# A change to a kernel

A Trainium2 kernel in raw Bass. Each change is traced through the code before it is run; then its result is given, and at the end why.

## The inputs

From the reference program:

~~~python
kernel_name = 'mk_lm_tower_d1_tok_ids512_r4_312ec1'
~~~

The reference program's inputs, by name, type and shape:

~~~text
x: int32 [128, 128]
L0_tok_pos_table: float32 [512, 128]
L0_tok_nest_table: float32 [16, 128]
L0_tok_seg_table: float32 [8, 128]
L0_tok_W: float32 [384, 128]
L0_attn_wq: float32 [128, 8, 64]
L0_attn_bq: float32 [8, 64]
L0_attn_wk: float32 [128, 8, 64]
L0_attn_bk: float32 [8, 64]
L0_attn_wv: float32 [128, 8, 64]
L0_attn_bv: float32 [8, 64]
L0_attn_wo: float32 [8, 64, 128]
L0_attn_bo: float32 [128]
L0_ffn_router_w: float32 [8, 128]
L0_ffn_router_b: float32 [8]
L0_ffn_fc1_w: float32 [8, 512, 128]
L0_ffn_fc1_b: float32 [8, 512]
L0_ffn_fc2_w: float32 [8, 128, 256]
L0_ffn_fc2_b: float32 [8, 128]
~~~

## The kernel

This version passes the check below. Parts that the changes do not touch are left out, as marked.

~~~python
import numpy as np
import concourse.bass as bass
from concourse import mybir
from concourse.alu_op_type import AluOpType as ALU
from contextlib import ExitStack
S = 128
D = 128
HEADS, HD = 8, 64
PAIRS = HEADS // 2
NEST, SEG = 16, 8
PARTS = 3
CODES = PARTS * (NEST + SEG)
EXPERTS, HID = 8, 256
D2 = D + EXPERTS
FC1 = 2 * HID
GB = 4
OB = 2 * GB
BLK = 256
PART = D + 2
ROW = 2 * PART
TOKEN, BASE, TARGET = D + 1, PART, ROW - 1
WEIGHT = (ROW - 2, D)
GOES_TO = (TARGET, TOKEN)
W1ROW = 2 * FC1 + 4
TOPK = 2
LISTS = TOPK * EXPERTS
XBUFS = 8
WBUFS = 4
NEG_INF = -10000000000.0
HUGE = 3.0e38
EPS = 1e-5
LEAD = 64
SW_LEAD = 16
PER_SEQUENCE = ("project", "probsT", "mix", "scale1")
def octet_steps(octets_done):
    steps = []
    def late(*step):
        if step[1] + octets_done * (OB if step[0] in PER_SEQUENCE else 2) >= 0:
            steps.append(step)
    for k in range(OB):
        half, n = k // GB, k % GB
        steps.append(("scores", k))
        steps.append(("query", half + 1, n))
        late("scale1", k - 1)
        steps.append(("max", k))
        steps.append(("value", half + 1, n))
        steps.append(("key", half + 1, n))
        if n == 0:
            steps.append(("embed", half + 2))
        elif n == 1:
            steps.append(("embed_r", half + 2))
        elif n == 2:
            steps.append(("normT", half + 2))
        elif n == 3:
            late("route_ranks", half - 2)
        late("probsT", k - 1)
        late("project", k - 2)
        steps.append(("exp", k, 0))
        late("mix", k - 1)
        if n == 0:
            steps.append(("stats", half + 2))
            late("route_rows", half - 3)
        elif n == 1:
            steps.append(("norm", half + 2))
            late("route_top", half - 2)
        elif n == 2:
            steps.append(("xlo", half + 2))
            late("route_choose", half - 2)
            late("route_norm", half - 1)
        elif n == 3:
            steps.append(("onehot", half + 3))
            late("route_scale", half - 1)
            late("route_weight", half - 2)
        steps.append(("scale0", k))
        if n == 0:
            steps.append(("rstd", half + 2))
            late("scatter", half - 3, 0, GB)
        elif n == 1:
            late("scatter", half - 3, GB, TOPK * GB)
        elif n == 2:
            late("route_rstd", half - 1)
        elif n == 3:
            steps.append(("residual", half + 1))
        if octets_done == 0:
            steps.extend(("pad", n) for n in ((2 * k, 2 * k + 1) if k < GB else (GB + k,)))
            steps.append(("w1_hi", k))
        if octets_done == 1:
            steps.append(("w1_lo", k))
        steps.append(("exp", k, 1))
    return steps
FINAL = (
# ... lines 92 to 101 left out
    steps = []
# ... lines 103 to 107 left out
        if k < GB:
            steps += [("value", 1, k), ("key", 1, k)]
        steps += [("probsT", k - 1), ("project", k - 2), ("exp", k, 0), ("mix", k - 1)]
        steps += [*FINAL[k][0], ("scale0", k), *FINAL[k][1], ("exp", k, 1)]
    steps += [("scale1", OB - 1), ("probsT", OB - 1), ("project", OB - 2), ("mix", OB - 1), ("project", OB - 1)]
    steps += [(w, 1) for w in ("route_norm", "route_rstd", "route_logits", "route_top", "route_choose", "route_ranks",
                               "route_apply", "route_weight", "route_rows")]
    return steps + [("scatter", 1, 0, 4), ("scatter", 0, 4, 8), ("scatter", 1, 4, 8)]
def first_steps():
    steps = [("split", 0)] + [(w, 0) for w in ("onehot", "embed", "embed_r", "stats", "rstd")] + [("onehot", 1)]
    steps += [("norm", 0), ("normT", 0), ("embed", 1), ("embed_r", 1), ("xlo", 0), ("bias", 0)]
    behind = ((("stats", 1), ("rstd", 1)), (("norm", 1), ("normT", 1)), (("xlo", 1),), (("onehot", 2), ("residual", 0)))
    for n in range(PAIRS):
        steps += [(w, 0, n) for w in ("query", "value", "key")] + [*behind[n]]
    return steps
def build(nc, a, out, codes_dram, xs, spare, nseq):
    F32, F32R, BF16, I32 = mybir.dt.float32, mybir.dt.float32r, mybir.dt.bfloat16, mybir.dt.int32
    ACT = mybir.ActivationFunctionType
    AX = mybir.AxisListType.X
# ... lines 127 to 129 left out
    NT = nseq * S
    PH = NT // BLK + EXPERTS
    R = NT + BLK
    PR = EXPERTS * (R + BLK)
    TRASH = LISTS + EXPERTS
    ctx = ExitStack()
    with ctx:
        def sb(name, shape, dt=F32):
            return ctx.enter_context(nc.sbuf_tensor(name, shape, dt))
        def sem(name):
            return ctx.enter_context(nc.semaphore(name))
        led = []
        def led_sem(name):
            s = sem(name)
            led.append(s)
            return s
# ... lines 146 to 154 left out
        w_hi = sb("w_hi", [128, 3, HEADS * HD], F32R)
        w_lo = sb("w_lo", [128, 3, HEADS * HD], F32R)
        bias_qk = sb("bias_qk", [128, 2, PAIRS])
        bias_q8 = sb("bias_q8", [128, PAIRS])
        bias_vT = sb("bias_vT", [128, PAIRS])
        bias_v = sb("bias_v", [128, PAIRS, S])
# ... lines 161 to 163 left out
        onehot = sb("onehot", [CODES, GB * S], BF16)
        h = [sb(f"h{i}", [S, GB, D2]) for i in range(2)]
        stats = sb("stats", [S, GB, 6]); moments = sb("moments", [S, GB, 2])
# ... lines 167 to 174 left out
        def scratch(room, parts, cols, dt=F32):
            at = taken[room]
            n = cols // 2 if dt == BF16 else cols
            taken[room] += n
            t = v[room][0:parts].rearrange("p a b -> p (a b)")[:, at:at + n]
            return t if dt == F32 else t.bitcast(dt)
# ... lines 181 to 186 left out
        w_raw = qT[0][:, 0:3]
        centre = scratch(1, 128, 128); w_embT = scratch(1, 128, 3 * D); w_oT = scratch(1, 128, HEADS * HD)
        bias_oT = scratch(1, 128, 1); bias_oTs = scratch(1, 128, S)
# ... lines 190 to 231 left out
        y = [t[:].rearrange("p a b -> p (a b)")[:, m * ROW:(m + 1) * ROW].rearrange("p (r c) -> p r c", r=2)
             for t in (*probs, masked[0]) for m in range(HEADS * S // ROW)][0:XBUFS]
        x3_hi = [xT_hi[0][:, 0:BLK], xT_hi[1][:, 0:BLK]]; x3_lo = [xT_lo[0][:, 0:BLK], xT_lo[1][:, 0:BLK]]
        gate = [masked[1][:, 4 * i:4 * i + 4].rearrange("p (a b) s -> p a (b s)", a=2) for i in range(2)]
        actT = [probsT[:, 4 * i:4 * i + 4].rearrange("p (a b) s -> p a (b s)", a=2) for i in range(2)]
        ps = ctx.enter_context(nc.psum_tensor("ps", [128, 8, 512], F32))
        SCORES, PROBST, MIX, QUERY, KEY, VALUE = 0, 2, 4, 5, 6, 7
        s_const = sem("s_const"); s_x = sem("s_x"); s_w = sem("s_w"); s_wqkv = sem("s_wqkv"); s_codes = sem("s_codes")
        s_codes_out = sem("s_codes_out"); s_pads = sem("s_pads"); s_pads_out = sem("s_pads_out"); s_pool = sem("s_pool"); s_dve = sem("s_dve"); s_table_ps = sem("s_table_ps")
        s_table = sem("s_table"); s_whi = sem("s_whi"); s_wlo = sem("s_wlo"); s_bias_v = sem("s_bias_v"); s_wr = sem("s_wr"); s_bo = sem("s_bo"); s_br = sem("s_br"); s_codes_more = sem("s_codes_more"); act_in = sem("act_in"); s_centre = sem("s_centre"); s_wc_ps = sem("s_wc_ps"); s_wc = sem("s_wc"); s_ext_ps = sem("s_ext_ps"); s_ext = sem("s_ext"); s_bias_o_ps = sem("s_bias_o_ps"); s_bias_o = sem("s_bias_o")
        codes_in = [led_sem("codes_in0"), led_sem("codes_in1")]
        onehot_ready = led_sem("onehot_ready"); embed_full = led_sem("embed_full"); embedded = led_sem("embedded")
        moments_ready = led_sem("moments_ready"); normed_ready = led_sem("normed_ready"); normT_full = led_sem("normT_full")
        xhi_ready = led_sem("xhi_ready"); xlo_ready = led_sem("xlo_ready")
        qk_full = led_sem("qk_full"); qk_ready = led_sem("qk_ready"); v_full = led_sem("v_full"); v_ready = led_sem("v_ready")
        scores_full = led_sem("scores_full"); masked_ready = led_sem("masked_ready"); max_ready = led_sem("max_ready")
        probs_ready = led_sem("probs_ready"); pTa_full = led_sem("pTa_full"); pTb_full = led_sem("pTb_full")
        pTa_ready = led_sem("pTa_ready"); pTb_ready = led_sem("pTb_ready"); mix_full = led_sem("mix_full")
        mixT_ready = led_sem("mixT_ready")
# ... lines 251 to 278 left out
        s_w1 = sem("s_w1"); s_w2 = sem("s_w2"); s_b1 = sem("s_b1"); s_w1hi = sem("s_w1hi"); s_w1lo = sem("s_w1lo"); s_wrT = sem("s_wrT"); b2_ready = led_sem("b2_ready"); based = led_sem("based")
        s_zero = sem("s_zero"); wait_carried = sem("wait_carried"); s_trash = sem("s_trash")
        block = ctx.enter_context(nc.Block())
        xs_parts = xs[1].rearrange("n (a c) -> (n a) c", a=2)
        def bank_of(kind, G, opening):
            if not opening:
                return VALUE
            return {"embed": (SCORES, PROBST), "embed_r": (SCORES + 1, PROBST + 1), "normT": (VALUE, MIX)}[kind][G]
        def carry_wait(eng):
            eng.sem_inc(wait_carried, 1)
        XB, H1, H2, YB = [0, 7], [1, 3], [2, 4], [5, 6]
        @block.sync
        def _(sp):
            sp.dma_start(x_raw[:], a["x"]).then_inc(s_x, 16)
            sp.dma_start(w_router[:], a["wr"]).then_inc(s_wr, 16)
            sp.dma_start(w_embT[:], a["w_embT"]).then_inc(s_wrT, 16)
            sp.dma_start(w_oT[:], a["woT"]).then_inc(s_wrT, 16)
# ... lines 296 to 298 left out
            sp.dma_start(segT[:], a["segT"]).then_inc(s_w, 16)
            sp.dma_start(bias_oT[:], a["boT"]).then_inc(s_bo, 16)
            for n, w in enumerate(("wq", "wk", "wv")):
                sp.dma_start(w_raw[:, n], a[w]).then_inc(s_wqkv, 16)
            sp.dma_start(bias_qk[:, 0], a["bq"]).then_inc(s_wqkv, 16)
            sp.dma_start(bias_qk[:, 1], a["bk"]).then_inc(s_wqkv, 16)
            sp.dma_start(bias_vT[:], a["bv"]).then_inc(s_wqkv, 16)
            sp.dma_start(bias_o[:, 0:D], a["bo"].broadcast_to([128, D])).then_inc(s_wqkv, 16)
            sp.dma_start(w_o[:, :, 0:D], a["wo"].rearrange("(c p) n -> p c n", c=PAIRS)).then_inc(s_wqkv, 16)
            sp.dma_start(bias_r[:], a["br"].broadcast_to([S, EXPERTS])).then_inc(s_br, 16)
            sp.wait_ge(s_codes, 2)
            cd = codes_dram.rearrange("k (b s) -> b k s", s=S)
            sp.dma_start(cd[0:nseq], codes_sb[:]).then_inc(s_codes_out, 16)
            sp.wait_ge(s_codes_out, 16)
            def load_codes(G, par):
                sp.wait_ge(onehot_ready, LEAD + G - 1)
                sp.dma_start(code_rows[par][0:PARTS * NEST], codes_dram[0:1, bass.ds(G * GB * S, GB * S)].broadcast_to([PARTS * NEST, GB * S])).then_inc(codes_in[par], 16)
                sp.dma_start(code_rows[par][PARTS * NEST:CODES], codes_dram[1:2, bass.ds(G * GB * S, GB * S)].broadcast_to([PARTS * SEG, GB * S])).then_inc(codes_in[par], 16)
            def pad_pair(n):
# ... lines 318 to 330 left out
            def octet(o, steps):
                for st in steps:
# ... lines 333 to 338 left out
                    if st[0] == "route_norm":
                        G = 2 * o + st[1]
# ... lines 341 to 345 left out
            def load_rows(k, i, j):
                sp.wait_ge(added[j], SW_LEAD + 32 * i)
                carry_wait(sp)
                first = sp.value_load(table[0:1, bass.ds(XBUFS * i + j, 1)], min_val=0, max_val=PR - BLK)
                sp.dma_start(xt[j], xs[k][bass.ds(first, BLK)].rearrange("(p r) c -> p r c", r=2)).then_inc(xt_in[j], 16)
            def load_part(i, j, part):
                if part == 0:
                    sp.wait_ge(added[j], SW_LEAD + 32 * i)
                    carry_wait(sp)
                first = sp.value_load(table[0:1, XBUFS * i + j:XBUFS * i + j + 1], min_val=0, max_val=PR - BLK)
                cols = slice(part * PART, (part + 1) * PART)
                rows = xs[1][bass.ds(first, BLK)].rearrange("(p r) c -> p r c", r=2)
                sp.dma_start(xt[j][:, :, cols], rows[:, :, cols]).then_inc((xt_in, base_in)[part][j], 16)
            load_codes(0, 0)
            load_codes(1, 1)
            sp.dma_start(cd[nseq:nseq + 2 * OB], codes_sb[0:2 * OB]).then_inc(s_codes_more, 16)
            load_codes(2, 0)
            sp.dma_start(w1_parts[:, :, FC1:2 * FC1].bitcast(F32), a["w1"].rearrange("p (e c) -> p e c", e=EXPERTS)).then_inc(s_w1, 16)
            sp.dma_start(w1_parts[:, :, 2 * FC1:W1ROW].bitcast(F32), a["b1"].rearrange("p (e c) -> p e c", e=EXPERTS)).then_inc(s_b1, 16)
            sp.dma_start(w2[:], a["w2"]).then_inc(s_w2, 16)
            sp.dma_start(b2_all[:], a["b2"].broadcast_to([S, EXPERTS * D])).then_inc(s_w2, 16)
            sp.wait_ge(s_codes_more, 16)
            for o in range(2):
                octet(o, octet_steps(o))
# ... lines 370 to 391 left out
        def _(pool):
            own = [0]
            def link(ins):
                own[0] += 1
                ins.then_inc(p_own, 1)
                pool.wait_ge(p_own, own[0])
            pool.iota(small[:, 0:1], pattern=[[0, 1]], base=0, channel_multiplier=1,
                      allow_small_or_imprecise_dtypes=True).then_inc(s_const, 1)
            link(pool.memset(ident[:], 0.0))
            link(pool.affine_select(out=ident[:], in_=ident[:], compare_op=ALU.not_equal, fill=1.0, base=0,
                                    pattern=[[-1, 128]], channel_multiplier=1))
            pool.tensor_scalar(centre[:], ident[:], -1.0 / D, None, ALU.add).then_inc(s_centre, 1)
            link(pool.memset(bias_o[:, D:D2], 0.0))
            link(pool.memset(causal[:], HUGE))
# ... lines 406 to 420 left out
            link(pool.memset(tiles_9[:], 0.0))
            link(pool.memset(tab_zero[:], 0.0))
            link(pool.memset(tab_e7[:], 0.0))
            for n in range(XBUFS):
                link(pool.memset(powers[:, n:n + 1], float(EXPERTS ** n)))
            link(pool.memset(pad_rows[:], 0.0))
            link(pool.iota(normed2[1][:, :, TOKEN:TOKEN + 1].bitcast(I32), pattern=[[S, GB], [0, 1]], base=-GB * S, channel_multiplier=1))
            pool.memset(zeros[:], 0.0).then_inc(s_zero, 1)
            pool.memset(minus_half[:], -0.5).then_inc(s_pool, 1)
            def step(o, st):
                kind, i = st[0], st[1]
                if kind == "rstd":
                    G = 2 * o + i
                    pool.wait_ge(moments_ready, LEAD + G + 1)
                    pool.wait_ge(normed_ready, LEAD + G)
                    carry_wait(pool)
                    pool.tensor_scalar(var_eps[:], moments[:, :, 1], EPS, None, ALU.add).then_inc(var_ready, 1)
                    pool.wait_ge(var_ready, LEAD + G + 1)
                    pool.tensor_tensor(rstd[:], var_eps[:], minus_half[:], ALU.pow).then_inc(rstd_ready, 1)
                elif kind == "route_rstd":
                    G = 2 * o + i
# ... lines 442 to 447 left out
                elif kind in ("route_scale", "route_apply"):
                    G = 2 * o + i
# ... lines 450 to 464 left out
                    b, par = OB * o + i, i % 2
                    pool.wait_ge(inv0_ready, LEAD + b + 1)
                    carry_wait(pool)
                    pool.tensor_tensor(probs[par][:, 0:4], probs[par][:, 0:4], inv_sums[par][:, 0:4].unsqueeze(2).broadcast_to([S, 4, S]),
                                       ALU.mult).then_inc(scaled0, 1)
                elif kind == "w1_lo":
                    pool.wait_ge(s_w1hi, i + 1)
                    pool.tensor_tensor(w1_parts[:, i, FC1:2 * FC1], w1_parts[:, i, FC1:2 * FC1].bitcast(F32),
                                       w1_parts[:, i, 0:FC1].bitcast(F32), ALU.subtract).then_inc(s_w1lo, 1)
                elif kind == "split":
                    pool.wait_ge(s_whi, 2)
                    pool.tensor_tensor(w_lo[:], w_raw[:], w_hi[:].bitcast(F32), ALU.subtract).then_inc(s_wlo, 1)
                elif kind == "residual":
                    G = 2 * o + i
                    pool.wait_ge(embedded, LEAD + G + 1)
                    pool.wait_ge(embedded_r, LEAD + G + 1)
                    pool.wait_ge(h2_ready, LEAD + GB * (G - 1))
                    pool.tensor_tensor(residual[i % 2][:], h[i % 2][:], bias_o[:].unsqueeze(1).broadcast_to([S, GB, D2]),
                                       ALU.add).then_inc(residual_ready, 1)
                elif kind == "route_ranks":
                    G = 2 * o + i
                    pool.wait_ge(ranks_ready, LEAD + G + 1)
                    pool.wait_ge(filled_next, LEAD + G)
                    carry_wait(pool)
                    for j in range(GB):
                        pool.tensor_tensor(filled[:, j + 1], filled[:, j], ranks[:, 1, :, j], ALU.add).then_inc(filled_step, 1)
# ... lines 491 to 508 left out
            pool.wait_ge(s_zero, 1)
            for n, s in enumerate([*scattered[0], *scattered[1], *added]):
                pool.dma_start(spare[n:n + 1], zeros[0:1]).then_inc(s, SW_LEAD)
            pool.wait_ge(s_pool, 1)
            pool.tensor_copy(filled[:, 0], region[:]).then_inc(filled_start, 1)
            pool.wait_ge(filled_start, LEAD + 1)
            for st in first_steps():
                if st[0] == "residual":
                    pool.wait_ge(s_bias_o, 1)
                step(0, st)
            for o in range(2):
                for st in octet_steps(o):
                    step(o, st)
            with pool.Fori(2, octets - 1) as o:
                for st in octet_steps(2):
                    step(o, st)
            steps = final_steps()
            n = steps.index(("route_ranks", 1)) + 1
            for st in steps[:n]:
# ... lines 528 to 542 left out
        def _(act):
            for s in led[0::2]:
                act.sem_inc(s, LEAD)
            act.wait_ge(s_const, 1)
            nc.scalar.copy(table_in[0:CODES], small[:, 0:1]).then_inc(act_in, 1)
            act.wait_ge(s_wc_ps, 1)
            nc.scalar.copy(w_c[:], ps[:, KEY, 0:EXPERTS]).then_inc(s_wc, 1)
            act.wait_ge(s_ext_ps, 1)
            act.wait_ge(s_w, 16 * 4)
            nc.scalar.copy(w_emb[:, :, D:D2], ps[:, KEY, EXPERTS:4 * EXPERTS].rearrange("p (c e) -> p c e", c=3)).then_inc(s_ext, 1)
            nc.scalar.copy(w_o[:, :, D:D2], ps[:, KEY, 4 * EXPERTS:8 * EXPERTS].rearrange("p (c e) -> p c e", c=PAIRS)).then_inc(s_ext, 1)
            act.wait_ge(s_wqkv, 16 * 8)
            nc.scalar.mul(bias_q8[:], bias_qk[:, 0], HD ** -0.5).then_inc(s_whi, 1)
            nc.scalar.copy(w_hi[:], w_raw[:]).then_inc(s_whi, 1)
            act.wait_ge(s_zero, 1)
            def halve(n, z):
                act.wait_ge(x3T_full, LEAD + n + 1)
                act.wait_ge(h2_full, LEAD + n - 1)
                nc.scalar.copy(x3_hi[z], ps[:, XB[z], 0:BLK]).then_inc(x3hi_ready, 1)
            def weights(n, j, e):
                act.wait_ge(actT_ready, LEAD + 2 * (n - WBUFS + 1))
                carry_wait(act)
                act.dma_start(w1_now[j % WBUFS][:].bitcast(F32), w1_parts[:, bass.ds(e, 1)].bitcast(F32).rearrange("p a c -> p (a c)")).then_inc(w1_in[j % WBUFS], 16)
                act.wait_ge(y_ready, LEAD + n - XBUFS + 1)
                nc.scalar.copy(b2_now[j][:], b2_all[:, bass.ds(e * D, D)]).then_inc(b2_ready, 1)
            def block_of(n, j, experts, last=False, ahead=True):
                z = j % 2
                act.wait_ge(h1_full, LEAD + n + 1)
                act.wait_ge(actT_ready, LEAD + 2 * (n - 1))
                for f in range(2):
                    nc.scalar.activation(gate[z][:, f], ps[:, H1[z], f * BLK:(f + 1) * BLK], ACT.Silu,
                                         bias=b1_now[j % WBUFS][:, f:f + 1]).then_inc(gate_ready, 1)
                if ahead:
                    weights(n + WBUFS - 1, (j + WBUFS - 1) % XBUFS, (experts >> (3 * j)) & (EXPERTS - 1))
                if not last:
                    halve(n + 2, z)
            def step(o, st, opening=False):
                kind, i = st[0], st[1]
                if kind == "normT":
                    G, par = 2 * o + i, i % 2
                    act.wait_ge(normT_full, LEAD + G + 1)
                    act.wait_ge(v_full, LEAD + GB * (G - 1))
                    act.wait_ge(qk_full, LEAD + 2 * PAIRS * (G - 1))
                    nc.scalar.copy(xT_hi[par][:], ps[:, bank_of("normT", G, opening)]).then_inc(xhi_ready, 1)
                elif kind in ("query", "key"):
                    G, par, pair = 2 * o + i, i % 2, st[2]
                    n = 2 * pair + (kind == "key")
                    act.wait_ge(qk_full, LEAD + 2 * PAIRS * G + n + 1)
                    if n == 0:
                        act.wait_ge(scores_full, LEAD + GB * (G - 1))
                    if kind == "query":
                        nc.scalar.activation(qT[par][:, pair], ps[:, QUERY], ACT.Identity, bias=bias_q8[:, pair:pair + 1],
                                             scale=HD ** -0.5).then_inc(qk_ready, 1)
                    else:
                        nc.scalar.activation(kT[par][:, pair], ps[:, KEY], ACT.Identity, bias=bias_qk[:, 1, pair:pair + 1],
                                             scale=1.0).then_inc(qk_ready, 1)
                elif kind == "value":
                    G, par, j = 2 * o + i, i % 2, st[2]
                    act.wait_ge(v_full, LEAD + GB * G + j + 1)
                    act.wait_ge(mix_full, LEAD + GB * (G - 2) + j + 1)
                    nc.scalar.copy(v[par][:, j], ps[:, VALUE]).then_inc(v_ready, 1)
                elif kind == "exp":
                    b, par, half = OB * o + i, i % 2, st[2]
                    if half == 0:
                        act.wait_ge(max_ready, LEAD + b + 1)
                        act.wait_ge(pTb_full, LEAD + b - 1)
                    for n in range(half * PAIRS, (half + 1) * PAIRS):
                        ins = nc.scalar.activation(probs[par][:, n], masked[par][:, n], ACT.Exp, bias=neg_max[par][:, n:n + 1],
                                                   scale=1.0, accum_out=sums[par][:, n:n + 1])
                    ins.then_inc(probs_ready if half else exp0_ready, 1)
                elif kind == "probsT":
                    b = OB * o + i
                    act.wait_ge(pTa_full, LEAD + b + 1)
                    act.wait_ge(mix_full, LEAD + b)
                    nc.scalar.copy(probsT[:, 0:4], ps[:, PROBST]).then_inc(pTa_ready, 1)
                elif kind == "route_ranks":
                    G = 2 * o + i
                    act.wait_ge(gap_ready, LEAD + G + 1)
                    act.wait_ge(weight1_ready, LEAD + G)
                    nc.scalar.activation(gap_exp[:], gap[:], ACT.Exp).then_inc(gap_exp_ready, 1)
                elif kind == "w1_hi":
                    act.wait_ge(s_w1, 16)
                    nc.scalar.copy(w1_parts[:, i, 0:FC1], w1_parts[:, i, FC1:2 * FC1].bitcast(F32)).then_inc(s_w1hi, 1)
                elif kind == "mix":
                    b = OB * o + i
                    act.wait_ge(mix_full, LEAD + b + 1)
                    act.wait_ge(project_full, LEAD + b)
                    nc.scalar.copy(mixedT[:], ps[:, MIX]).then_inc(mixT_ready, 1)
# ... lines 631 to 650 left out
            def experts_of(i):
                return act.value_load(table_p[0:1, bass.ds(i, 1)], min_val=0, max_val=EXPERTS ** XBUFS - 1)
# ... lines 653 to 665 left out
        def _(dve):
            own = [0]
            def link(ins):
                own[0] += 1
                ins.then_inc(s_dve, 1)
                dve.wait_ge(s_dve, own[0])
            V = nc.vector
# ... lines 673 to 695 left out
            link(V.tensor_copy(part_code[:], p))
            link(V.memset(acc, 0.0))
            for edge, code_step, part_step in ((NEST, -NEST, 1), (2 * NEST, -NEST, 1), (n3, -NEST, -2),
                                               (n3 + SEG, -SEG, 1), (n3 + 2 * SEG, -SEG, 1)):
                link(V.tensor_scalar(cmp_, p, float(edge), None, ALU.is_ge))
                link(V.scalar_tensor_tensor(part_code[:], cmp_, float(code_step), part_code[:], ALU.mult, ALU.add))
                link(V.scalar_tensor_tensor(acc, cmp_, float(part_step), acc, ALU.mult, ALU.add))
            for n in range(PARTS):
                link(V.tensor_scalar(part_mask[:, n:n + 1], acc, float(n), None, ALU.is_equal))
            dve.wait_ge(s_table_ps, 1)
            link(V.tensor_copy(pos_emb[:], ps[:, VALUE, 0:D2]))
            link(V.tensor_copy(t_full[:], ps[0:CODES, VALUE, D2:2 * D2]))
            link(V.tensor_copy(t_hi[:], t_full[:]))
            link(V.tensor_tensor(t_rest[:], t_full[:], t_hi[:], ALU.subtract))
            link(V.tensor_copy(t_mid[:], t_rest[:]))
            link(V.tensor_tensor(t_rest2[:], t_rest[:], t_mid[:], ALU.subtract))
            link(V.tensor_copy(t_lo[:], t_rest2[:]))
            link(V.tensor_scalar(t_acc[:], t_hi[:], part_mask[:, 0:1], None, ALU.mult))
            link(V.scalar_tensor_tensor(t_acc[:], t_mid[:], part_mask[:, 1:2], t_acc[:], ALU.mult, ALU.add))
            V.scalar_tensor_tensor(code_table[:], t_lo[:], part_mask[:, 2:3], t_acc[:], ALU.mult, ALU.add).then_inc(s_table, 1)
            dve.wait_ge(s_bo, 16)
            V.tensor_copy(bias_oTs[:], bias_oT[:].broadcast_to([128, S])).then_inc(s_wc, 1)
            dve.wait_ge(s_wqkv, 16 * 8)
            V.tensor_copy(bias_v[:], bias_vT[:].unsqueeze(2).broadcast_to([128, PAIRS, S])).then_inc(s_bias_v, 1)
            dve.wait_ge(s_table, 1)
            dve.wait_ge(s_pool, 1)
            def step(o, st, opening=False):
                kind, i = st[0], st[1]
                G, b, par = 2 * o + i, OB * o + i, i % 2
                if kind == "onehot":
                    dve.wait_ge(codes_in[par], LEAD + 16 * (G - par + 2))
                    dve.wait_ge(embed_r_full, LEAD + G)
                    V.tensor_scalar(onehot[:], code_rows[par][:], part_code[:], None, ALU.is_equal).then_inc(onehot_ready, 1)
                elif kind == "embed":
                    dve.wait_ge(embed_full, LEAD + G + 1)
                    dve.wait_ge(residual_ready, LEAD + G - 1)
                    V.tensor_tensor(h[par][:, :, 0:D], ps[:, bank_of(kind, G, opening)].rearrange("p (j d) -> p j d", j=GB),
                                    pos_emb[:, 0:D].unsqueeze(1).broadcast_to([S, GB, D]), ALU.add).then_inc(embedded, 1)
                elif kind == "embed_r":
                    dve.wait_ge(embed_r_full, LEAD + G + 1)
                    V.tensor_tensor(h[par][:, :, D:D2], ps[:, bank_of(kind, G, opening), 0:GB * EXPERTS].rearrange("p (j e) -> p j e", j=GB),
                                    pos_emb[:, D:D2].unsqueeze(1).broadcast_to([S, GB, EXPERTS]), ALU.add).then_inc(embedded_r, 1)
                elif kind == "stats":
                    dve.wait_ge(embedded, LEAD + G + 1)
                    dve.wait_ge(normed_ready, LEAD + G)
                    for j in range(GB):
                        ins = V.bn_stats(stats[:, j], h[par][:, j, 0:D])
# ... lines 743 to 746 left out
                        ins = V.bn_aggr(moments[:, j], stats[:, j])
                    ins.then_inc(moments_ready, 1)
                elif kind == "norm":
                    dve.wait_ge(rstd_ready, LEAD + G + 1)
                    dve.wait_ge(normT_full, LEAD + G)
                    for j in range(GB):
                        ins = V.tensor_scalar(normed[:, j], h[par][:, j, 0:D], moments[:, j, 0:1], rstd[:, j:j + 1],
                                              ALU.subtract, ALU.mult)
                    ins.then_inc(normed_ready, 1)
                elif kind == "bias":
                    dve.wait_ge(s_bias_o_ps, 1)
                    V.tensor_tensor(bias_o[:], ps[:, MIX, 0:D2], bias_o[:], ALU.add).then_inc(s_bias_o, 1)
                elif kind == "xlo":
                    dve.wait_ge(xhi_ready, LEAD + G + 1)
                    V.tensor_tensor(xT_lo[par][:], ps[:, bank_of("normT", G, opening)], xT_hi[par][:].bitcast(F32), ALU.subtract).then_inc(xlo_ready, 1)
                elif kind == "scores":
                    dve.wait_ge(scores_full, LEAD + b + 1)
                    dve.wait_ge(probs_ready, LEAD + b - 1)
                    V.tensor_tensor(masked[par][:], ps[:, SCORES:SCORES + 2].rearrange("p a (n k) -> p (a n) k", n=4),
                                    causal[:].unsqueeze(1).broadcast_to([S, HEADS, S]), ALU.min).then_inc(masked_ready, 1)
                elif kind == "max":
                    dve.wait_ge(masked_ready, LEAD + b + 1)
                    V.tensor_reduce(neg_max[par][:], masked[par][:], AX, ALU.max, negate=True).then_inc(max_ready, 1)
                elif kind == "probsT":
                    dve.wait_ge(pTb_full, LEAD + b + 1)
# ... lines 772 to 826 left out
                elif kind == "route_choose":
                    dve.wait_ge(gap_exp_ready, LEAD + G)
                    V.tensor_tensor(gap[:], top[:, :, 1], top[:, :, 0], ALU.subtract).then_inc(gap_ready, 1)
                    dve.wait_ge(top_at_ready, LEAD + G + 1)
                    dve.wait_ge(chosen_ready, LEAD + 2 * G)
# ... lines 832 to 860 left out
            def raw_logits(G, par):
                dve.wait_ge(rstd2_ready, LEAD + G + 1)
                V.tensor_tensor(raw[:], h2[par][:, :, D:D2], rstd2[:].unsqueeze(2).broadcast_to([S, GB, EXPERTS]), ALU.mult).then_inc(raw_ready, 1)
            def apply_norm(o, i, par):
                for k in range(TOPK):
                    dve.wait_ge(scattered[par][k], SW_LEAD + 16 * GB * (o + (i - par) // 2))
                for j in range(GB):
                    ins = V.tensor_scalar(normed2[par][:, j, 0:D], h2[par][:, j, 0:D], moments2[:, j, 0:1], rstd2[:, j:j + 1],
                                          ALU.subtract, ALU.mult)
                ins.then_inc(normed2_ready, 1)
            def add_bias(G):
                dve.wait_ge(raw_ready, LEAD + G + 1)
                dve.wait_ge(top_at_ready, LEAD + G)
                V.tensor_tensor(logits[:], raw[:],
                                bias_r[:].unsqueeze(1).broadcast_to([S, GB, EXPERTS]), ALU.add).then_inc(logits_ready, 1)
            def group_turn(o, i):
                return o + (0 if i >= 0 else -1)
            table_steps = [0]
            def link_table(ins):
                table_steps[0] += 1
                ins.then_inc(table_own, 1)
                dve.wait_ge(table_own, LEAD + table_steps[0])
            def count_blocks():
                dve.wait_ge(ends_ready, LEAD + 1)
                link_table(V.tensor_copy(ends_f[:, :, 0:EXPERTS], ends[:].rearrange("p (k e) -> p k e", k=TOPK)))
                link_table(V.tensor_tensor(tiles_f[:], ends_f[:, :, 0:EXPERTS], region[0:1], ALU.subtract))
                link_table(V.tensor_scalar(tiles_i[:], tiles_f[:], float(BLK - 1), None, ALU.add))
                link_table(V.tensor_scalar(tiles_i[:], tiles_i[:], 8, None, ALU.logical_shift_right))
                link_table(V.tensor_copy(tiles_9[:, :, 0:EXPERTS], tiles_i[:]))
                link_table(V.scalar_tensor_tensor(origin[:], tiles_9[:], float(-BLK), ends_f[:], ALU.mult, ALU.add))
                link_table(V.tensor_tensor(apart[:], origin[:, :, 1:EXPERTS + 1], ends_f[:, :, 0:EXPERTS], ALU.subtract))
# ... lines 892 to 907 left out
            def rest(n, z):
                dve.wait_ge(x3hi_ready, LEAD + n + 1)
                V.tensor_tensor(x3_lo[z], ps[:, XB[z], 0:BLK], x3_hi[z].bitcast(F32), ALU.subtract).then_inc(x3lo_ready, 1)
            def give(k, i, j):
                dve.wait_ge(fc2_full, LEAD + XBUFS * i + j + 1)
                dve.wait_ge(added[j], SW_LEAD + 32 * i)
                dve.wait_ge(based, LEAD + XBUFS * i + j + 1)
                for r in range(2):
                    ins = V.scalar_tensor_tensor(y[j][:, r, 0:D], ps[:, YB[j % 2], r * D:(r + 1) * D], xt[j][:, r, WEIGHT[k]:WEIGHT[k] + 1],
                                                 xt[j][:, r, BASE:BASE + D], ALU.mult, ALU.add)
                ins.then_inc(y_ready, 1)
            def base(k, i, j, apart=False):
                dve.wait_ge(xt_in[j], LEAD + 16 * (i + 1))
                if apart:
                    dve.wait_ge(base_in[j], LEAD + 16)
                dve.wait_ge(b2_ready, LEAD + XBUFS * i + j + 1)
                for r in range(2):
                    ins = V.scalar_tensor_tensor(xt[j][:, r, BASE:BASE + D], b2_now[j][:], xt[j][:, r, WEIGHT[k]:WEIGHT[k] + 1],
                                                 xt[j][:, r, BASE:BASE + D], ALU.mult, ALU.add)
                ins.then_inc(based, 1)
            def block_of(n, j):
                z = j % 2
                dve.wait_ge(h2_full, LEAD + n + 1)
                dve.wait_ge(fc2_full, LEAD + n - 1)
                for f in range(2):
                    dve.wait_ge(gate_ready, LEAD + 2 * n + f + 1)
                    V.scalar_tensor_tensor(actT[z][:, f], ps[:, H2[z], f * BLK:(f + 1) * BLK], b1_now[j % WBUFS][:, 2 + f:3 + f], gate[z][:, f],
                                           ALU.add, ALU.mult).then_inc(actT_ready, 1)
            for st in first_steps():
                step(0, st, opening=True)
            dve.wait_ge(s_br, 16)
            for o in range(2):
                for st in octet_steps(o):
# ... lines 941 to 948 left out
            turns = PH // XBUFS
            def turn(k, i, before, first=False, last=False):
                apart = first and k > 0
                for j in range(XBUFS):
# ... lines 953 to 970 left out
            for k in range(TOPK):
                turn(k, k * turns, None, first=True)
                with dve.Fori(k * turns + 1, (k + 1) * turns - 1) as i:
                    turn(k, i, i - 1)
                turn(k, (k + 1) * turns - 1, (k + 1) * turns - 2, last=(k == TOPK - 1))
                give(k, (k + 1) * turns - 1, XBUFS - 1)
        @block.tensor
        def _(pe):
            T = nc.tensor
            for s in led[1::2]:
                pe.sem_inc(s, LEAD)
            pe.wait_ge(s_centre, 1)
            pe.wait_ge(s_wr, 16)
            T.matmul(ps[:, KEY, 0:EXPERTS], centre[:], w_router[:], start=True, stop=True).then_inc(s_wc_ps, 1)
            pe.wait_ge(s_wc, 1)
            pe.wait_ge(s_wrT, 32)
            for c in range(3):
                T.matmul(ps[:, KEY, (1 + c) * EXPERTS:(2 + c) * EXPERTS], w_embT[:, c * 128:(c + 1) * 128], w_c[:], start=True, stop=True)
            for c in range(PAIRS):
                ins = T.matmul(ps[:, KEY, (4 + c) * EXPERTS:(5 + c) * EXPERTS], w_oT[:, c * 128:(c + 1) * 128], w_c[:], start=True, stop=True)
            ins.then_inc(s_ext_ps, 1)
            pe.wait_ge(s_w, 16 * 4)
            pe.wait_ge(s_ext, 1)
            T.matmul(ps[:, VALUE, 0:D2], posT[:], w_emb[:, 0], start=True, stop=True, skip_group_check=True)
            T.matmul(ps[0:CODES, VALUE, D2:2 * D2], nestT[:], w_emb[:, 1], start=False, stop=False, skip_group_check=True)
            T.matmul(ps[0:CODES, VALUE, D2:2 * D2], segT[:], w_emb[:, 2], start=False, stop=True, skip_group_check=True).then_inc(s_table_ps, 1)
            pe.wait_ge(s_bias_v, 1)
            pe.wait_ge(s_ext, 2)
            pe.wait_ge(s_wc, 2)
            for n in range(PAIRS):
                T.matmul(ps[:, MIX, 0:D2], bias_v[:, n], w_o[:, n], start=(n == 0), stop=False)
            T.matmul(ps[:, MIX, D:D2], bias_oTs[:], w_c[:], start=False, stop=True).then_inc(s_bias_o_ps, 1)
            pe.wait_ge(s_table, 1)
            pe.wait_ge(s_pool, 1)
            def three(dst, w_hi_, w_lo_, x_hi_, x_lo_):
                T.matmul(dst, w_hi_, x_hi_, start=True, stop=False)
                T.matmul(dst, w_hi_, x_lo_, start=False, stop=False)
                return T.matmul(dst, w_lo_, x_hi_, start=False, stop=True)
            def step(o, st, opening=False, final=False):
                kind, i = st[0], st[1]
                G, b, par = 2 * o + i, OB * o + i, i % 2
                if kind == "embed":
# ... lines 1013 to 1028 left out
                elif kind == "normT":
# ... lines 1030 to 1032 left out
                    elif G == 1:
                        pe.wait_ge(s_bias_o, 1)
                    pe.wait_ge(embedded_r, LEAD + G + 1)
                    pe.wait_ge(normed_ready, LEAD + G + 1)
                    for j in range(GB):
                        ins = T.transpose(ps[:, bank, j * S:(j + 1) * S], normed[:, j], ident[:])
                    ins.then_inc(normT_full, 1)
                elif kind == "query":
# ... lines 1041 to 1046 left out
                    cols = slice(pair * 128, (pair + 1) * 128)
                    three(ps[:, QUERY], w_hi[:, 0, cols], w_lo[:, 0, cols], xT_hi[par][:], xT_lo[par][:]).then_inc(qk_full, 1)
                elif kind == "key":
                    pair = st[2]
                    pe.wait_ge(qk_ready, LEAD + 2 * PAIRS * G + 2 * pair)
                    cols = slice(pair * 128, (pair + 1) * 128)
                    three(ps[:, KEY], w_hi[:, 1, cols], w_lo[:, 1, cols], xT_hi[par][:], xT_lo[par][:]).then_inc(qk_full, 1)
                elif kind == "value":
                    j = st[2]
# ... lines 1056 to 1068 left out
                    cols = slice(j * S, (j + 1) * S)
                    three(ps[:, VALUE], xT_hi[par][:, cols], xT_lo[par][:, cols], w_hi[:, 2], w_lo[:, 2]).then_inc(v_full, 1)
                elif kind == "scores":
                    j, gp = i % GB, (i // GB) % 2
# ... lines 1073 to 1129 left out
            def rows_in(n, i, j):
                z = j % 2
                pe.wait_ge(xt_in[j], LEAD + 16 * (i + 1))
                pe.wait_ge(x3lo_ready, LEAD + n - 1)
                for r in range(2):
                    ins = T.transpose(ps[:, XB[z], r * S:(r + 1) * S], xt[j][:, r, 0:D], ident[:])
                ins.then_inc(x3T_full, 1)
            def fc1(i, j, side):
                z, bank, full = j % 2, (H1, H2)[side], (h1_full, h2_full)[side]
                for f in range(2):
                    cols = slice(side * HID + f * 128, side * HID + (f + 1) * 128)
                    lows = slice(FC1 + side * HID + f * 128, FC1 + side * HID + (f + 1) * 128)
                    ins = three(ps[:, bank[z], f * BLK:(f + 1) * BLK], w1_now[j % WBUFS][:, cols], w1_now[j % WBUFS][:, lows],
                                x3_hi[z], x3_lo[z])
                ins.then_inc(full, 1)
            def fc2(n, j, e):
                z = j % 2
                pe.wait_ge(actT_ready, LEAD + 2 * (n + 1))
                pe.wait_ge(y_ready, LEAD + n - 1)
                for r in range(2):
                    for half in range(2):
                        ins = T.matmul(ps[:, YB[z], r * D:(r + 1) * D], actT[z][:, half, r * S:(r + 1) * S],
                                       w2[:, bass.ds(e * 2 * D + half * D, D)], start=(half == 0), stop=(half == 1))
                ins.then_inc(fc2_full, 1)
# ... lines 1154 to 1196 left out
def kernel(**i):
# ... lines 1198 to 1219 left out
    a = {k: nc.dram_tensor("in_" + k, v.shape, mybir.dt.from_np(v.dtype), kind="ExternalInput").ap() for k, v in laid.items()}
    tokens = nseq * S
    out = nc.dram_tensor("out_h", (tokens + (LISTS + EXPERTS) * BLK, D), mybir.dt.float32, kind="ExternalOutput").ap()
    xs = [nc.dram_tensor(f"xs{k}", (EXPERTS * (tokens + 2 * BLK) + k * (LISTS + EXPERTS) * BLK, ROW), mybir.dt.float32, kind="Internal").ap()
          for k in range(TOPK)]
    spare = nc.dram_tensor("spare", (2 * TOPK + XBUFS, D), mybir.dt.float32, kind="Internal").ap()
    codes = nc.dram_tensor("codes", (2, (nseq + 2 * OB) * S), mybir.dt.bfloat16, kind="Internal").ap()
# ... lines 1227 to 1230 left out
~~~

## The check

Each version is built for the chip and then run in the instruction-level simulator with its race detector on. The run must end, and the outputs must be finite and agree with the reference within bounds. A version can fail by a data race, a semaphore race, a deadlock, NaN or inf, wrong values, a read of memory that it has not written, or a refusal by the build. The simulator fills memory that was never written with NaN and refuses most reads of bytes that still belong to an earlier tile.

## Change 1, to the kernel above

~~~diff
--- before.py
+++ after.py
@@ -114,7 +114,7 @@
                                "route_apply", "route_weight", "route_rows")]
     return steps + [("scatter", 1, 0, 4), ("scatter", 0, 4, 8), ("scatter", 1, 4, 8)]
 def first_steps():
-    steps = [("split", 0)] + [(w, 0) for w in ("onehot", "embed", "embed_r", "stats", "rstd")] + [("onehot", 1)]
+    steps = [(w, 0) for w in ("onehot", "split", "embed", "embed_r", "stats", "rstd")] + [("onehot", 1)]
     steps += [("norm", 0), ("normT", 0), ("embed", 1), ("embed_r", 1), ("xlo", 0), ("bias", 0)]
     behind = ((("stats", 1), ("rstd", 1)), (("norm", 1), ("normT", 1)), (("xlo", 1),), (("onehot", 2), ("residual", 0)))
     for n in range(PAIRS):
@@ -238,7 +238,7 @@
         SCORES, PROBST, MIX, QUERY, KEY, VALUE = 0, 2, 4, 5, 6, 7
         s_const = sem("s_const"); s_x = sem("s_x"); s_w = sem("s_w"); s_wqkv = sem("s_wqkv"); s_codes = sem("s_codes")
         s_codes_out = sem("s_codes_out"); s_pads = sem("s_pads"); s_pads_out = sem("s_pads_out"); s_pool = sem("s_pool"); s_dve = sem("s_dve"); s_table_ps = sem("s_table_ps")
-        s_table = sem("s_table"); s_whi = sem("s_whi"); s_wlo = sem("s_wlo"); s_bias_v = sem("s_bias_v"); s_wr = sem("s_wr"); s_bo = sem("s_bo"); s_br = sem("s_br"); s_codes_more = sem("s_codes_more"); act_in = sem("act_in"); s_centre = sem("s_centre"); s_wc_ps = sem("s_wc_ps"); s_wc = sem("s_wc"); s_ext_ps = sem("s_ext_ps"); s_ext = sem("s_ext"); s_bias_o_ps = sem("s_bias_o_ps"); s_bias_o = sem("s_bias_o")
+        s_table = sem("s_table"); s_whi = sem("s_whi"); s_wlo = sem("s_wlo"); s_bias_v = sem("s_bias_v"); s_wr = sem("s_wr"); s_bo = sem("s_bo"); s_bos = sem("s_bos"); s_br = sem("s_br"); s_codes_more = sem("s_codes_more"); act_in = sem("act_in"); s_centre = sem("s_centre"); s_wc_ps = sem("s_wc_ps"); s_wc = sem("s_wc"); s_ext_ps = sem("s_ext_ps"); s_ext = sem("s_ext"); s_bias_o_ps = sem("s_bias_o_ps"); s_bias_o = sem("s_bias_o")
         codes_in = [led_sem("codes_in0"), led_sem("codes_in1")]
         onehot_ready = led_sem("onehot_ready"); embed_full = led_sem("embed_full"); embedded = led_sem("embedded")
         moments_ready = led_sem("moments_ready"); normed_ready = led_sem("normed_ready"); normT_full = led_sem("normT_full")
@@ -427,7 +427,7 @@
             link(pool.iota(normed2[1][:, :, TOKEN:TOKEN + 1].bitcast(I32), pattern=[[S, GB], [0, 1]], base=-GB * S, channel_multiplier=1))
             pool.memset(zeros[:], 0.0).then_inc(s_zero, 1)
             pool.memset(minus_half[:], -0.5).then_inc(s_pool, 1)
-            def step(o, st):
+            def step(o, st, opening=False):
                 kind, i = st[0], st[1]
                 if kind == "rstd":
                     G = 2 * o + i
@@ -471,13 +471,12 @@
                     pool.wait_ge(s_w1hi, i + 1)
                     pool.tensor_tensor(w1_parts[:, i, FC1:2 * FC1], w1_parts[:, i, FC1:2 * FC1].bitcast(F32),
                                        w1_parts[:, i, 0:FC1].bitcast(F32), ALU.subtract).then_inc(s_w1lo, 1)
-                elif kind == "split":
-                    pool.wait_ge(s_whi, 2)
-                    pool.tensor_tensor(w_lo[:], w_raw[:], w_hi[:].bitcast(F32), ALU.subtract).then_inc(s_wlo, 1)
                 elif kind == "residual":
                     G = 2 * o + i
                     pool.wait_ge(embedded, LEAD + G + 1)
                     pool.wait_ge(embedded_r, LEAD + G + 1)
+                    if opening:
+                        pool.wait_ge(normed_ready, LEAD + G + 2)
                     pool.wait_ge(h2_ready, LEAD + GB * (G - 1))
                     pool.tensor_tensor(residual[i % 2][:], h[i % 2][:], bias_o[:].unsqueeze(1).broadcast_to([S, GB, D2]),
                                        ALU.add).then_inc(residual_ready, 1)
@@ -515,7 +514,7 @@
             for st in first_steps():
                 if st[0] == "residual":
                     pool.wait_ge(s_bias_o, 1)
-                step(0, st)
+                step(0, st, opening=True)
             for o in range(2):
                 for st in octet_steps(o):
                     step(o, st)
@@ -554,6 +553,8 @@
             act.wait_ge(s_wqkv, 16 * 8)
             nc.scalar.mul(bias_q8[:], bias_qk[:, 0], HD ** -0.5).then_inc(s_whi, 1)
             nc.scalar.copy(w_hi[:], w_raw[:]).then_inc(s_whi, 1)
+            for s in led[1::2][0:2 * len(led) // 5]:
+                act.sem_inc(s, LEAD)
             act.wait_ge(s_zero, 1)
             def halve(n, z):
                 act.wait_ge(x3T_full, LEAD + n + 1)
@@ -702,6 +703,10 @@
                 link(V.scalar_tensor_tensor(acc, cmp_, float(part_step), acc, ALU.mult, ALU.add))
             for n in range(PARTS):
                 link(V.tensor_scalar(part_mask[:, n:n + 1], acc, float(n), None, ALU.is_equal))
+            dve.wait_ge(s_bo, 16)
+            V.tensor_copy(bias_oTs[:], bias_oT[:].broadcast_to([128, S])).then_inc(s_bos, 1)
+            dve.wait_ge(s_wqkv, 16 * 8)
+            V.tensor_copy(bias_v[:], bias_vT[:].unsqueeze(2).broadcast_to([128, PAIRS, S])).then_inc(s_bias_v, 1)
             dve.wait_ge(s_table_ps, 1)
             link(V.tensor_copy(pos_emb[:], ps[:, VALUE, 0:D2]))
             link(V.tensor_copy(t_full[:], ps[0:CODES, VALUE, D2:2 * D2]))
@@ -713,10 +718,6 @@
             link(V.tensor_scalar(t_acc[:], t_hi[:], part_mask[:, 0:1], None, ALU.mult))
             link(V.scalar_tensor_tensor(t_acc[:], t_mid[:], part_mask[:, 1:2], t_acc[:], ALU.mult, ALU.add))
             V.scalar_tensor_tensor(code_table[:], t_lo[:], part_mask[:, 2:3], t_acc[:], ALU.mult, ALU.add).then_inc(s_table, 1)
-            dve.wait_ge(s_bo, 16)
-            V.tensor_copy(bias_oTs[:], bias_oT[:].broadcast_to([128, S])).then_inc(s_wc, 1)
-            dve.wait_ge(s_wqkv, 16 * 8)
-            V.tensor_copy(bias_v[:], bias_vT[:].unsqueeze(2).broadcast_to([128, PAIRS, S])).then_inc(s_bias_v, 1)
             dve.wait_ge(s_table, 1)
             dve.wait_ge(s_pool, 1)
             def step(o, st, opening=False):
@@ -753,6 +754,9 @@
                         ins = V.tensor_scalar(normed[:, j], h[par][:, j, 0:D], moments[:, j, 0:1], rstd[:, j:j + 1],
                                               ALU.subtract, ALU.mult)
                     ins.then_inc(normed_ready, 1)
+                elif kind == "split":
+                    dve.wait_ge(s_whi, 2)
+                    V.tensor_tensor(w_lo[:], w_raw[:], w_hi[:].bitcast(F32), ALU.subtract).then_inc(s_wlo, 1)
                 elif kind == "bias":
                     dve.wait_ge(s_bias_o_ps, 1)
                     V.tensor_tensor(bias_o[:], ps[:, MIX, 0:D2], bias_o[:], ALU.add).then_inc(s_bias_o, 1)
@@ -977,8 +981,6 @@
         @block.tensor
         def _(pe):
             T = nc.tensor
-            for s in led[1::2]:
-                pe.sem_inc(s, LEAD)
             pe.wait_ge(s_centre, 1)
             pe.wait_ge(s_wr, 16)
             T.matmul(ps[:, KEY, 0:EXPERTS], centre[:], w_router[:], start=True, stop=True).then_inc(s_wc_ps, 1)
@@ -996,10 +998,12 @@
             T.matmul(ps[0:CODES, VALUE, D2:2 * D2], segT[:], w_emb[:, 2], start=False, stop=True, skip_group_check=True).then_inc(s_table_ps, 1)
             pe.wait_ge(s_bias_v, 1)
             pe.wait_ge(s_ext, 2)
-            pe.wait_ge(s_wc, 2)
+            pe.wait_ge(s_bos, 1)
             for n in range(PAIRS):
                 T.matmul(ps[:, MIX, 0:D2], bias_v[:, n], w_o[:, n], start=(n == 0), stop=False)
             T.matmul(ps[:, MIX, D:D2], bias_oTs[:], w_c[:], start=False, stop=True).then_inc(s_bias_o_ps, 1)
+            for s in led[1::2][2 * len(led) // 5:]:
+                pe.sem_inc(s, LEAD)
             pe.wait_ge(s_table, 1)
             pe.wait_ge(s_pool, 1)
             def three(dst, w_hi_, w_lo_, x_hi_, x_lo_):
~~~

### Trace

1. The diff in order.
- `first_steps`: `("split", 0)` goes from before `onehot` to after it.
- New semaphore `s_bos`, outside `led`.
- GpSimd `step` gains `opening`, loses the `split` branch (`s_whi`, `w_lo`, `s_wlo`), and gets `normed_ready >= LEAD + G + 2` in `residual`. The opening loop passes `opening=True`.
- ScalarE raises the first `2 * len(led) // 5` entries of `led[1::2]` after the `w_hi` copy.
- VectorE fills `bias_oTs` (now `s_bos`) and `bias_v` before `s_table_ps`, and gains `split`.
- TensorE loses its first loop, waits `s_bos >= 1` instead of `s_wc >= 2`, and raises the remaining odd entries after the `MIX` matmuls.

2. Is each odd entry raised exactly once? With L entries, `led[1::2]` has L//2, and the cut is 2L//5, never above L//2. For L = 60 that is 24 and 6; for L = 61, 24 and 6. The slices `[0:c]` and `[c:]` partition the list. The even entries keep the first ScalarE loop. The lead total stays 64 everywhere.

3. Can a late lead block something needed to reach it? ScalarE gets there through `s_const`, `s_wc_ps`, `s_ext_ps`, `s_w >= 64` and `s_wqkv >= 128`, none of them in `led`. TensorE needs `s_centre`, `s_wr`, `s_wc`, `s_wrT`, `s_w`, `s_ext`, `s_bias_v` and `s_bos`, again none in `led`. VectorE reaches the two new copies through `link` on `s_dve` plus `s_bo` and `s_wqkv`; lines 673 to 695 are left out. The eight `s_wqkv` transfers (three weights, three biases, `bias_o`, `w_o`) are all issued before the first printed blocking wait of the sync queue, `s_codes >= 2`. GpSimd may stand at `filled_start >= LEAD + 1`, but it has already given `s_centre` and `s_pool`. No cycle appears.

4. Can a late lead let a wait pass by the wrong increments? `codes_in[1]` has index 1. `load_codes(1, 1)` waits `onehot_ready >= 64` and its two transfers add 32, unordered with the ScalarE lead. The reader wants `LEAD + 16 * (1 - 1 + 2)` = 96 = 64 + 32, so all are needed in either order. The next load into that parity is `load_codes(3, 1)`, held by `onehot_ready >= LEAD + 2`.

5. The same question for `moments_ready`, index 5. VectorE adds 1 for group 0 to the lead of 64. GpSimd wants 65, which needs both. The second increment cannot stand in for the lead, because `stats` 1 waits `normed_ready >= LEAD + 1`, behind `rstd` 0 and hence behind the lead. For `embed_full`, index 3, the first read wants 65 and the count without the lead is tiny. Slack waits such as `normT_full >= LEAD + 0` wait for the lead only; TensorE increments it after `normed_ready >= 65`, which VectorE gives after that slack wait. No small wait value is reachable by progress increments alone.

6. Do the tail leads on TensorE collide with its own progress increments? The printed `step` function is defined below the new loop, so every `embed` or `normT` increment by TensorE follows it in program order. Other engines' increments commute with it, as in step 5.

7. `split` on VectorE. It waits `s_whi >= 2`, given by the completed `w_hi` copy, which itself follows `s_wqkv >= 128`. VectorE has also waited `s_wqkv >= 128` itself, so `w_raw` is there. Operands are SBUF fp32 and fp32r tiles starting at partition 0, legal for this engine. `s_wlo` still gets 1. The TensorE wait on it must be in left-out lines, which the diff does not touch; that line cannot be quoted.

8. `w_raw` is `qT[0][:, 0:3]`. Is it overwritten before `split` reads it? ScalarE writes `qT[0]` after `qk_full >= LEAD + 1`, after a matmul that also needs `xlo_ready`-related work. In the VectorE list `split` stands second and `xlo` 0 far behind it. That the query matmul waits for `w_lo` is in left-out lines; the producer's semaphore and value are unchanged.

9. What leaves GpSimd with `s_whi >= 2`? It gave GpSimd an order after the weight transfers, including `bias_o`. The reader of `bias_o` is `residual`, preceded by `s_bias_o >= 1`, whose VectorE producer has waited `s_wqkv` and `s_pool`. `rstd` reads `moments` behind `moments_ready`. Nothing printed relied on the dropped wait.

10. New GpSimd wait: `residual` 0 wants `normed_ready >= 66`, so both `norm` 0 and `norm` 1. GpSimd's order is `rstd` 0, `rstd` 1, `residual` 0. `norm` 1 wants `rstd_ready >= 66`, already given, and `normT_full >= 65`, from `normT` 0. On VectorE, `norm` 1 sits in `behind[1]`, with `xlo` 0 and `bias` 0 before it, neither needing `residual_ready`. `embed` 0 and 1 want `residual_ready` at 63 and 64, the lead alone. TensorE's `normT` 1 wants `s_bias_o`, from VectorE `bias` 0, which needs only `s_bias_o_ps`. The chain ends without returning to `residual` 0.

11. The moved copies. `bias_oTs` is written behind `s_bo >= 16`; `scratch` advances `taken[room]`, so its columns are disjoint from `w_embT`, `w_oT`, `centre` and `bias_oT`. TensorE reads it behind `s_bos >= 1`, and `w_c` behind `s_wc >= 1`. Could the early copy have satisfied `s_wc >= 1` before `w_c` was written? It now increments `s_bos`, so `s_wc` has only the ScalarE source. `bias_v` has its own tile and `s_bias_v` follows `s_wqkv >= 128`, which also covers the `w_o[:, :, 0:D]` transfer read by the `MIX` matmuls; `s_ext >= 2` covers the other columns.

12. PSUM: the earlier `MIX` matmuls may overlap VectorE reading `VALUE`. The Trainium skill's PSUM page puts collisions per bank and quadrant; `MIX` is bank 4 and `VALUE` bank 7. The opening steps reuse `VALUE` only behind `s_table >= 1`, which follows those reads. `v[1]`, holding `bias_oTs`, is rewritten by `value` of group 1, behind TensorE work issued after those matmuls.

13. No fault was found on printed lines. The riskiest change is the unordered late lead; the exact sums such as 96 and 65, needing both lead and progress, close it. The riskiest new access is `w_lo` on VectorE, closed by `dve.wait_ge(s_whi, 2)` on its inputs. Some doubt remains over left-out waits and how strictly the detector treats commuting increments. The forecast is that the version passes.

Verdict before the run: it passes the check (chance of passing: 81 in 100).

### Result

The version passed the check. It also gave the right result on a Trainium2 chip.

## Why change 1 passed

A near version failed with a semaphore race:

~~~text
SemaphoreRace: DVE (I-4294) increments semaphore 122:s_wc from 1 to 2 and is not ordered after PE (I-6861)'s wait for it >= 1, which can be met by Activation (I-2079) (incremented it to 1) and also by this update: on hardware the wait may pass after either.
~~~

From that version to this one:

~~~diff
--- before.py
+++ after.py
@@ -239,5 +239,5 @@
         s_const = sem("s_const"); s_x = sem("s_x"); s_w = sem("s_w"); s_wqkv = sem("s_wqkv"); s_codes = sem("s_codes")
         s_codes_out = sem("s_codes_out"); s_pads = sem("s_pads"); s_pads_out = sem("s_pads_out"); s_pool = sem("s_pool"); s_dve = sem("s_dve"); s_table_ps = sem("s_table_ps")
-        s_table = sem("s_table"); s_whi = sem("s_whi"); s_wlo = sem("s_wlo"); s_bias_v = sem("s_bias_v"); s_wr = sem("s_wr"); s_bo = sem("s_bo"); s_br = sem("s_br"); s_codes_more = sem("s_codes_more"); act_in = sem("act_in"); s_centre = sem("s_centre"); s_wc_ps = sem("s_wc_ps"); s_wc = sem("s_wc"); s_ext_ps = sem("s_ext_ps"); s_ext = sem("s_ext"); s_bias_o_ps = sem("s_bias_o_ps"); s_bias_o = sem("s_bias_o")
+        s_table = sem("s_table"); s_whi = sem("s_whi"); s_wlo = sem("s_wlo"); s_bias_v = sem("s_bias_v"); s_wr = sem("s_wr"); s_bo = sem("s_bo"); s_bos = sem("s_bos"); s_br = sem("s_br"); s_codes_more = sem("s_codes_more"); act_in = sem("act_in"); s_centre = sem("s_centre"); s_wc_ps = sem("s_wc_ps"); s_wc = sem("s_wc"); s_ext_ps = sem("s_ext_ps"); s_ext = sem("s_ext"); s_bias_o_ps = sem("s_bias_o_ps"); s_bias_o = sem("s_bias_o")
         codes_in = [led_sem("codes_in0"), led_sem("codes_in1")]
         onehot_ready = led_sem("onehot_ready"); embed_full = led_sem("embed_full"); embedded = led_sem("embedded")
@@ -705,5 +705,5 @@
                 link(V.tensor_scalar(part_mask[:, n:n + 1], acc, float(n), None, ALU.is_equal))
             dve.wait_ge(s_bo, 16)
-            V.tensor_copy(bias_oTs[:], bias_oT[:].broadcast_to([128, S])).then_inc(s_wc, 1)
+            V.tensor_copy(bias_oTs[:], bias_oT[:].broadcast_to([128, S])).then_inc(s_bos, 1)
             dve.wait_ge(s_wqkv, 16 * 8)
             V.tensor_copy(bias_v[:], bias_vT[:].unsqueeze(2).broadcast_to([128, PAIRS, S])).then_inc(s_bias_v, 1)
@@ -999,5 +999,5 @@
             pe.wait_ge(s_bias_v, 1)
             pe.wait_ge(s_ext, 2)
-            pe.wait_ge(s_wc, 2)
+            pe.wait_ge(s_bos, 1)
             for n in range(PAIRS):
                 T.matmul(ps[:, MIX, 0:D2], bias_v[:, n], w_o[:, n], start=(n == 0), stop=False)
~~~

The riskiest edit is the earlier VectorE fill of `bias_oTs`. In the kernel before the change, it raised `s_wc` only after `dve.wait_ge(s_table_ps, 1)`. TensorE gives `s_table_ps` after passing its own wait for `s_wc` at 1, so the second increment was ordered behind that wait. The copy now stands above the `s_table_ps` wait and needs only `s_bo >= 16` and earlier VectorE work, so that ordering is gone.

The near version moved the copy but still used `.then_inc(s_wc, 1)`. The message reports this: the DVE increment from 1 to 2 is not ordered after PE's wait for `>= 1`, and either update can meet it. If the DVE update came first, TensorE could read `w_c` before ScalarE had written it (not run).

The passing version gives the copy `s_bos`, so `s_wc` has one printed source, `nc.scalar.copy(w_c[:], ...)`. The later `pe.wait_ge(s_bos, 1)` guards `bias_oTs`. The deciding rule behind the message: an increment that could also meet a wait must be ordered after that wait or after the increments that the wait counted.

The late leads hold too. For example, the `codes_in[1]` wait for 96 needs both the lead 64 and 32 from its two transfers.

The trace in hindsight. The forecast was right. Step 11 decided it: it asked whether the early copy could meet `s_wc >= 1`, and closed that with `s_bos`, the very fault of the near version. It did not state what had ordered the old increment, namely `s_table_ps`. Recounted: 64 + 32 = 96; for group 0, `LEAD + G + 2` is 66; `embed` 0 and 1 wait for 63 and 64. Steps 7 and 8 rested on left-out lines for the `s_wlo` wait, step 3 partly on left-out VectorE lines, and step 2 tried assumed list lengths, though its slice argument holds for any length. The pass removes, for the simulator, the doubt about commuting lead increments and the left-out waits, and the right result on the chip agrees with it.

To carry over. When a copy that raises a shared counting semaphore moves earlier, check whether the wait it moved above was what ordered its increment after another engine's lower wait on that semaphore. If so, and if nothing orders it after the increments that the lower wait counts, look for a separate semaphore or another ordering.
